# A change to a kernel

A Trainium2 kernel in Tile. Each change is traced through the code before it is run; then its result is given, and at the end why.

## The inputs

The reference program's inputs, by name, type and shape:

~~~text
x: float32 [4, 512, 512]
ctx_512: float32 [4, 512, 128]
L0_xattn_q_norm_w: float32 [512]
L0_xattn_k_norm_w: float32 [128]
L0_xattn_w_out: float32 [512, 512]
L0_ffn_W_router: float32 [512, 8]
L0_ffn_W_gate: float32 [512, 1376]
L0_ffn_W_up: float32 [512, 1376]
L0_ffn_W_down: float32 [1376, 512]
L0_ffn_sA_gate: float32 [512, 8]
L0_ffn_sB_gate: float32 [8, 1376]
L0_ffn_sA_up: float32 [512, 8]
L0_ffn_sB_up: float32 [8, 1376]
L0_ffn_sA_down: float32 [1376, 8]
L0_ffn_sB_down: float32 [8, 512]
L0_ffn_A_gate: float32 [8, 512, 8]
L0_ffn_B_gate: float32 [8, 8, 1376]
L0_ffn_A_up: float32 [8, 512, 8]
L0_ffn_B_up: float32 [8, 8, 1376]
L0_ffn_A_down: float32 [8, 1376, 8]
L0_ffn_B_down: float32 [8, 8, 512]
L0_ffn_expert_bias: float32 [8]
L1_xattn_W_k: float32 [128, 128]
L1_xattn_b_k: float32 [128]
L1_xattn_ln_gamma: float32 [512]
L1_xattn_ln_beta: float32 [512]
L1_ffn_router_w: float32 [64, 512]
L1_ffn_w_gate: float32 [64, 512, 192]
L1_ffn_w_up: float32 [64, 512, 192]
L1_ffn_w_down: float32 [64, 192, 512]
~~~

## The kernel

This version passes the check below. Parts that the changes do not touch are left out, as marked.

~~~python
import math
from contextlib import ExitStack
import concourse.bass as bass
import concourse.tile as tile
from concourse import mybir
from concourse.masks import make_causal_mask, make_identity
from concourse._compat import with_exitstack
F32 = mybir.dt.float32
F32R = mybir.dt.float32r
BF16 = mybir.dt.bfloat16
F16 = mybir.dt.float16
I32 = mybir.dt.int32
AF = mybir.ActivationFunctionType
ALU = mybir.AluOpType
AX = mybir.AxisListType
P = 128
B, T, C = 4, 512, 512
CK = 128
NT = B * T // P
TB = T // P
NC = C // P
NG, NN, HD = 4, 4, 32
NE0, RANK, DFF = 8, 8, 1376
RE = RANK * NE0 + RANK
FCH = [(f, min(P, DFF - f)) for f in range(0, DFF, P)]
NE, TOPK, F, CAP = 64, 8, 192, 128
ROWS = B * T + CAP
TINY = 2.0**-126
XE = C + NE
GROUPS = [(0, 1, 2), (3, 4, 5), (6, 7, 8), (9, 10)]
WA = 104
AHEAD, LEAST = 12, 12
RZ = P - RE
@with_exitstack
def kernel_body(ctx: ExitStack, tc: tile.TileContext, a: dict, out: bass.AP):
    nc = tc.nc
    pool = lambda name, bufs, **kw: tc.tile_pool(name=name, bufs=bufs, **kw)
    PSUM = bass.MemoryType.PSUM
    cst = ctx.enter_context(pool("cst", 1))
    sm = ctx.enter_context(pool("sm", 4))
    dram = ctx.enter_context(pool("dram", 1, space=bass.MemoryType.DRAM))
    ident = cst.tile([P, P], F32, name="ident")
    make_identity(nc, ident)
    nhalf = cst.tile([P, 8], F32, name="nhalf")
    nc.gpsimd.memset(nhalf, -0.5)
    def rpow(dst, src, eps):
        n = src.shape[1]
        e = sm.tile([P, 8], F32, tag="rpow", name="rpow")
        nc.vector.tensor_scalar(e[:, :n], src, eps, None, ALU.add)
        nc.gpsimd.tensor_tensor(dst, e[:, :n], nhalf[:, :n], ALU.pow)
    def moments(src, n=1):
        mv = sm.tile([P, n, 2], F32, tag=f"mv{n}", name="mv")
        for i, s in enumerate(src):
            st = sm.tile([P, 6], F32, tag="st", name="st")
            nc.vector.bn_stats(st, s)
            nc.vector.bn_aggr(mv[:, i, :], st)
        return mv
    def split(hi, lo, src):
        nc.scalar.copy(hi, src)
        nc.vector.tensor_tensor(lo, src, hi.bitcast(F32), ALU.subtract)
    def products(to, left, right, start, stop):
        pairs = ((0, 0), (0, 1), (1, 0))[: 2 * len(left) - 1]
        for k, (m, n) in enumerate(pairs):
            nc.tensor.matmul(to, left[m], right[n], start=start and k == 0, stop=stop and k == len(pairs) - 1)
    def spread(dst, src):
        if dst.shape[1] == 2:
            split(dst[:, 0], dst[:, 1], src)
        else:
            nc.scalar.copy(dst[:, 0], src)
    xd = [dram.tile([P, TB, C], F32, name=f"xd{b}") for b in range(B)]
    wr = ExitStack()
    wp = wr.enter_context(pool("wp", 1))
    at = ExitStack()
    ap = at.enter_context(pool("ap", 1, reuse_waits="tile"))
    pa = at.enter_context(pool("pa", 2, space=PSUM))
    PA_BUFS = {"s": 2, "st": 2, "av": 1, "den": 1, "tr": 2}
    def bank(tag):
        return pa.tile([P, 512], F32, tag=tag, name=f"ps_{tag}", bufs=PA_BUFS[tag])
    mask = ap.tile([P, 512], BF16, name="mask")
    nc.gpsimd.memset(mask[:, : 512 - P], 0.0)
    make_causal_mask(nc, mask[:, 512 - P :], mask_val=-1e30)
    identb = ap.tile([P, P], BF16, name="identb")
    nc.vector.tensor_copy(identb, ident)
    maskT = ap.tile([P, P], BF16, name="maskT")
# ... lines 85 to 88 left out
    sel = ap.tile([P, NG, HD], F32, name="sel")
# ... lines 90 to 92 left out
    rope = ap.tile([P, 2, TB, HD // 2], F32, name="rope")
    nc.sync.dma_start(rope, a["rope"].rearrange("s (i p) d -> p s i d", p=P))
    cos = ap.tile([P, TB, HD], F32, name="cos")
    sin = ap.tile([P, TB, HD], F32, name="sin")
# ... lines 97 to 100 left out
    qw = ap.tile([P, C], F32, name="qw")
    nc.gpsimd.dma_start(qw, a["L0_xattn_q_norm_w"].partition_broadcast(P))
    nc.vector.tensor_scalar(qw, qw, 1.0 / math.sqrt(HD), None, ALU.mult)
    kw = ap.tile([P, CK], F32, name="kw")
    nc.gpsimd.dma_start(kw, a["L0_xattn_k_norm_w"].partition_broadcast(P))
    def roped(dst, src, cs, sn, dims, eng):
        tmp = ap.tile([P, C], F32, tag="rtmp", name="rtmp")
        h2 = HD // 2
        s4 = src.rearrange("p (h s d) -> p h s d", s=2, d=h2)
        t4 = tmp.rearrange("p (h s d) -> p h s d", s=2, d=h2)
        for s in range(2):
            half = slice(s * h2, (s + 1) * h2)
            eng.tensor_tensor(dims(t4[:, :, s, :]), dims(s4[:, :, 1 - s, :]), sn(half), ALU.mult)
        view = lambda t: dims(t.rearrange("p (h d) -> p h d", d=HD))
        nc.vector.tensor_tensor(view(src), view(src), cs(slice(0, HD)), ALU.mult)
        nc.vector.tensor_tensor(dst, src, tmp, ALU.add)
    NH = NG * NN
    K4 = 3 * HD + 2
    state = {}
    k4s = [ap.tile([K4, NG, T], F32R, name=f"k4{i}") for i in range(2)]
    for k4 in k4s:
        nc.vector.memset(k4[3 * HD :].bitcast(F32), 1.0)
    def queries(b):
        eng = nc.gpsimd if b else nc.vector
        rows = slice(b * T, (b + 1) * T)
        x = ap.tile([P, TB, C], F32, tag="x", name="x", bufs=2)
        nc.sync.dma_start(x, a["x"][rows, :].rearrange("(i p) c -> p i c", p=P))
        ct = ap.tile([P, TB, CK], F32, tag="ct", name="ct", bufs=3)
        nc.sync.dma_start(ct, a["ctx_512"][rows, :].rearrange("(i p) c -> p i c", p=P))
        state[b] = {"ct": ct, "k4": k4s[b % 2], "qr": x}
        def keys():
            sq = ap.tile([P, TB, CK], F32, tag="sq", name="sq")
            nc.vector.tensor_tensor(sq, ct, ct, ALU.mult)
            rk = sm.tile([P, TB], F32, tag="rk", name="rk")
# ... lines 135 to 137 left out
            kn = ap.tile([P, TB, CK], F32, tag="sq", name="kn")
# ... lines 139 to 150 left out
        def keys_out():
# ... lines 152 to 155 left out
            kT = ap.tile([P, 2, T], F32R, tag="hl", name="kT", bufs=2)
            split(kT[:, 0], kT[:, 1], tr)
            side = dram.tile([NG, HD, 2, T], F32, tag="qside", name="kside", bufs=3)
# ... lines 159 to 163 left out
        def stats():
            mv = moments([x[:, i, :] for i in range(TB)], TB)
            rstd = sm.tile([P, TB], F32, tag="rstd4", name="rstd4")
            rpow(rstd, mv[:, :, 1], 1e-5)
            fac = sm.tile([P, TB], F32, tag="fac", name="fac")
            nc.vector.tensor_tensor(fac, rstd, rstd, ALU.mult)
            nc.vector.tensor_tensor(fac, fac, mv[:, :, 1], ALU.mult)
            rpow(fac, fac, 1e-5)
            nc.vector.tensor_tensor(fac, fac, rstd, ALU.mult)
            nb = sm.tile([P, TB], F32, tag="nb4", name="nb4")
            nc.vector.scalar_tensor_tensor(nb, mv[:, :, 0], -1.0, fac, ALU.mult, ALU.mult)
            state[b]["fac"], state[b]["nb"] = fac, nb
        def tile_(i):
            fac, nb = state[b]["fac"], state[b]["nb"]
            xq = x[:, i, :]
            nc.scalar.activation(xq, xq, AF.Identity, bias=nb[:, i : i + 1], scale=fac[:, i : i + 1])
            eng.tensor_tensor(xq, xq, qw, ALU.mult)
            roped(
                xq, xq,
                lambda half: cos[:, i, half].unsqueeze(1).to_broadcast([P, NH, half.stop - half.start]),
                lambda half: sin[:, i, half].unsqueeze(1).to_broadcast([P, NH, half.stop - half.start]),
                lambda t: t, eng,
            )
        return [stats, keys] + [lambda i=i: tile_(i) for i in range(TB)] + [keys_out]
    def turned_queries(b, g):
        qr = state[b]["qr"]
        tr = bank("tr")
        for i in range(TB):
            nc.tensor.transpose(tr[:, i * P : (i + 1) * P], qr[:, i, g * P : (g + 1) * P], ident)
        qT = ap.tile([P, 2, T], F32R, tag="hl", name="qT", bufs=2)
        split(qT[:, 0], qT[:, 1], tr)
        q4 = ap.tile([K4, NN, T], F32R, tag="q4", name="q4", bufs=4)
        side = dram.tile([NN, HD, 2, T], F32, tag="qside", name="qside", bufs=3)
        nc.sync.dma_start(side.rearrange("n d s t -> (n d) s t"), qT.bitcast(F32))
        for r, s in enumerate((0, 1, 0)):
            nc.sync.dma_start(q4[r * HD : (r + 1) * HD].bitcast(F32), side[:, :, s, :].rearrange("n d t -> d n t"))
        state[b, g] = {"q4": q4, "m": sm.tile([P, TB, NN], F32, tag="m", name="m"), "pt": {}, "sum": {}}
    def maxima(b, g, u):
# ... lines 202 to 213 left out
        for n, i in parts:
            w = (i + 1) * P
            junk = ap.tile([P, 512], BF16, tag="junk", name="junk", bufs=3)
# ... lines 217 to 221 left out
    def below(b, g):
        st = state[b, g]
        hl = sm.tile([P, TB, 2, NN], F32R, tag="mhl", name="mhl")
# ... lines 225 to 228 left out
        tr = bank("tr")
# ... lines 230 to 232 left out
        mT = ap.tile([2 * NN, T], F32R, tag="mT", name="mT", bufs=2)
# ... lines 234 to 239 left out
    def exponentials(b, g, u):
        st, k4 = state[b, g], state[b]["k4"]
        n = u // 5 * 2
        if u % 5 == 0:
            st["pt"][n // 2] = ap.tile([P, 2, 1280], F32, tag="pt", name="pt", bufs=4)
# ... lines 245 to 259 left out
        if u % 5 in (1, 4):
            tot = ap.tile([P, T - P], F32, tag="sum", name="sum", bufs=5)
            nc.gpsimd.tensor_tensor(tot, pt[:, n % 2, P:T], pt[:, n % 2, T : 2 * T - P], ALU.add)
            st["sum"][n] = tot
    def weighted(b, g, kc):
        st, sb = state[b, g], state[b]
        if kc == 0:
            st["av"] = bank("av")
        for n in range(NN):
            nc.tensor.matmul(
                st["av"][n * HD : (n + 1) * HD, kc * P :], sb["ct"][:, kc, g * HD : (g + 1) * HD],
                st["pt"][n // 2][:, n % 2, koff[kc] : koff[kc] + T - kc * P], start=kc == 0, stop=kc == TB - 1,
            )
        if kc == TB - 1:
            st["avs"] = ap.tile([P, T], F32, tag="avs", name="avs", bufs=4)
            nc.scalar.copy(st["avs"], st["av"])
    def summed(b, g, r):
        st, sb = state[b, g], state[b]
        if g == 0 and r == 0:
            sb["den"] = bank("den")
        lo, hi = r * P, T if r else P
        for n in range(NN):
            pt = st["pt"][n // 2][:, n % 2]
            by = st["sum"][n] if r == 1 else pt[:, koff[r] : koff[r] + hi - lo]
            nc.tensor.matmul(
                sb["den"][n * HD : (n + 1) * HD, lo:hi], sel[:, g, :], by,
                start=g == 0 and r == 0, stop=g == NG - 1 and r == TB - 1,
            )
    def inverses(b):
        sb = state[b]
        den = ap.tile([P, T], F32, tag="sq", name="dens")
        nc.scalar.copy(den, sb["den"])
        tr = bank("tr")
        for i in range(TB):
            nc.tensor.transpose(tr[:, i * P : (i + 1) * P], den[:, i * P : (i + 1) * P], ident)
        sb["inv"] = sm.tile([P, TB, NG, NN], F32, tag="inv", name="inv")
        nc.vector.reciprocal(
            sb["inv"], tr.rearrange("p (i n r) -> p i r n", i=TB, r=HD)[:, :, :NG, :]
        )
        sb["aT"] = ap.tile([P, 2, NG, T], F32R, tag="aT", name="aT")
    def scaled(b, g):
        sb = state[b]
        inv = ap.tile([P, TB, NN, HD], F32, tag="kr", name="inv")
        nc.scalar.copy(inv, sb["inv"][:, :, g, :].unsqueeze(3).to_broadcast([P, TB, NN, HD]))
        tr = bank("tr")
        for i in range(TB):
            nc.tensor.transpose(tr[:, i * P : (i + 1) * P], inv[:, i].rearrange("p n d -> p (n d)"), ident)
        avs = state[b, g]["avs"]
        nc.vector.tensor_tensor(avs, tr, avs, ALU.mult)
        split(sb["aT"][:, 0, g], sb["aT"][:, 1, g], avs)
    def output(b, i):
        aT = state[b]["aT"]
        x = ap.tile([P, C], F32, tag="xr", name="xr", bufs=2)
        nc.sync.dma_start(x, a["x"][b * T + i * P : b * T + (i + 1) * P, :])
        po = bank("tr")
        for g in range(NG):
            products(
                po, [aT[:, s, g, i * P : (i + 1) * P] for s in range(2)], [wo[:, s, g] for s in range(2)],
                g == 0, g == NG - 1,
            )
        nc.vector.tensor_tensor(x, po, x, ALU.add)
        nc.sync.dma_start(xd[b][:, i, :], x)
    A = wp.tile([P, 2, NC, WA + RE], F32R, name="A")
    bd = wp.tile([RE, 2, C], F32R, name="bd")
    def low_ranks():
        for c in range(0, NC, 2):
            raw = ap.tile([P, 2, WA + RE], F32, tag="kr", name="araw")
            nc.gpsimd.memset(raw[:, :, RE:96], 0.0)
            for lo, n, name in ((0, RE, "a_gate"), (96, NE0, "L0_ffn_W_router"), (WA, RE, "a_up")):
                nc.sync.dma_start(
                    raw[:, :, lo : lo + n], a[name][c * P : (c + 2) * P, :].rearrange("(c p) r -> p c r", p=P)
                )
            split(A[:, 0, c : c + 2], A[:, 1, c : c + 2], raw)
        raw = ap.tile([RE, C], F32, tag="kr", name="bdr")
        nc.sync.dma_start(raw, a["b_down"])
        split(bd[:, 0], bd[:, 1], raw)
    wo = ap.tile([P, 2, NG, C], F32R, name="wo")
    def out_weights(g):
        wor = ap.tile([P, C], F32, tag="xr", name="wor", bufs=2)
        nc.sync.dma_start(wor, a["w_out"][g * P : (g + 1) * P, :])
        split(wo[:, 0, g], wo[:, 1, g], wor)
    for part in queries(0):
        part()
    steps = [(b, g) for b in range(B) for g in range(NG)]
    SA = 2
    late, soon = [], []
    turned_queries(*steps[0])
    for k in range(-SA, len(steps) + 4):
# ... lines 348 to 352 left out
        if k == 0:
            low_ranks()
            for g in range(NG):
                out_weights(g)
        for u in range(10):
# ... lines 358 to 379 left out
    at.close()
    l1, l0 = ExitStack(), ExitStack()
    lc = l1.enter_context(pool("lc", 1, side="right", reuse_waits="tile"))
    odd = l1.enter_context(pool("odd", 1, side="right", reuse_waits="tile"))
    even = l0.enter_context(pool("even", 1, side="right", reuse_waits="tile"))
    lp = l0.enter_context(pool("lp", 1, side="right", reuse_waits="tile"))
    ps = ctx.enter_context(pool("ps", 2, space=PSUM, reuse_waits="tile"))
    ff = ExitStack()
    fp = ff.enter_context(pool("fp", 1, reuse_waits="tile"))
    PS_BUFS = {"gu": 3, "zd": 1, "po": 2, "l1": 2}
    def bank(tag):
        return ps.tile([P, 512], F32, tag=tag, name=f"ps_{tag}", bufs=PS_BUFS[tag])
    def transposed(dst, src, tag):
        tr = bank(tag)
        for c in range(NC):
            nc.tensor.transpose(tr[:, c * P : (c + 1) * P], src[:, c * P : (c + 1) * P], ident)
        spread(dst, tr.rearrange("p (c t) -> p c t", t=P))
    eb = fp.tile([P, NE0], F32, name="eb")
    nc.gpsimd.dma_start(eb, a["L0_ffn_expert_bias"].partition_broadcast(P))
    lower = fp.tile([P, NE0, NE0], F32, name="lower")
    nc.gpsimd.memset(lower, 0.0)
    for e in range(1, NE0):
        nc.gpsimd.memset(lower[:, e, :e], 1.0)
    wscr = [dram.tile([P, 2, 2, NC, P], F32R, name=f"wscr{j}") for j in range(len(FCH))]
    bscr = [dram.tile([P, 2, 2, P], F32R, name=f"bscr{j}") for j in range(len(FCH))]
    dscr = [dram.tile([P, 2, C + RE], F32R, name=f"dscr{j}") for j in range(len(FCH))]
    raws = {}
    def raw_tile(j):
        raws[j] = lp.tile([P, TB * XE], F32, tag="xe", name="raw") if j % 2 else lp.tile([P, 2 * NC * T], F32, tag="lT", name="raw")
    def wide(b, j):
        f, n = FCH[j]
        w = fp.tile([P, 2, 2, NC, P], F32R, tag="w", name="w", bufs=2)
        bw = fp.tile([P, 2, 2, P], F32R, tag="bw", name="bw", bufs=2)
        if b == 0:
            raw = raws[j][:, : 2 * NC * P].rearrange("p (k c f) -> p k c f", k=2, c=NC)
            for k, name in enumerate(("L0_ffn_W_gate", "L0_ffn_W_up")):
                nc.sync.dma_start(
                    raw[:, k, :, :n], a[name][:, f : f + n].rearrange("(c p) f -> p c f", p=P)
                )
            for k in range(2):
                split(w[:, 0, k, :, :n], w[:, 1, k, :, :n], raw[:, k, :, :n])
            nc.sync.dma_start(wscr[j].bitcast(F32)[:, :, :, :, :n], w.bitcast(F32)[:, :, :, :, :n])
        else:
            nc.sync.dma_start(w.bitcast(F32)[:, :, :, :, :n], wscr[j].bitcast(F32)[:, :, :, :, :n])
        bwf = bw.bitcast(F32)
        k1 = 2 * RE - RZ
        if b == 0:
            raw = fp.tile([RE, 2, P], F32, tag="braw", name="braw", bufs=2)
            for k, name in enumerate(("b_gate", "b_up")):
                nc.sync.dma_start(raw[:, k, :n], a[name][:, f : f + n])
            split(bw[:RE, :, 0, :n], bw[:RE, :, 1, :n], raw[:, :, :n])
            nc.sync.dma_start(bwf[RE:, :, 0, :n], bwf[:RZ, :, 0, :n])
            nc.sync.dma_start(bwf[RE:k1, :, 1, :n], bwf[RZ:RE, :, 0, :n])
            nc.sync.dma_start(bscr[j].bitcast(F32)[:k1, :, :, :n], bwf[:k1, :, :, :n])
            nc.sync.dma_start(bscr[j].bitcast(F32)[k1:, :, 0, :n], bwf[k1:, :, 0, :n])
        else:
            nc.sync.dma_start(bwf[:k1, :, :, :n], bscr[j].bitcast(F32)[:k1, :, :, :n])
            nc.sync.dma_start(bwf[k1:, :, 0, :n], bscr[j].bitcast(F32)[k1:, :, 0, :n])
        return w, bw
    def down(b, j):
        f, n = FCH[j]
        d = fp.tile([P, 2, C + RE], F32R, tag="d", name="d", bufs=4)
        if b == 0:
            raw = raws[j][:, 2 * NC * P : 2 * NC * P + C + RE]
            nc.sync.dma_start(raw[:n, :C], a["L0_ffn_W_down"][f : f + n, :])
            nc.sync.dma_start(raw[:n, C:], a["a_down"][f : f + n, :])
            split(d[:n, 0], d[:n, 1], raw[:n])
            nc.sync.dma_start(dscr[j].bitcast(F32)[:n], d.bitcast(F32)[:n])
        else:
            nc.sync.dma_start(d.bitcast(F32)[:n], dscr[j].bitcast(F32)[:n])
        return d
    def normed(b):
        x = (odd if b % 2 else even).tile([P, TB, C], F32, tag="x", name="x")
        nc.scalar.dma_start(x, xd[b])
        hT = fp.tile([P, 2, NC, T], F32R, tag="hT", name="hT")
        mv = moments([x[:, i, :] for i in range(TB)], TB)
        r = sm.tile([P, TB], F32, tag="rstd4", name="rstd4")
        rpow(r, mv[:, :, 1], 1e-5)
        for i in range(TB):
            h = lp.tile([P, C], F32, tag="h", name="h", bufs=4)
            nc.vector.tensor_scalar(h, x[:, i, :], mv[:, i, 0:1], r[:, i : i + 1], ALU.subtract, ALU.mult)
            transposed(hT[:, :, :, i * P : (i + 1) * P], h, "l1")
        return x, hT
    def ranks(lgT):
        lg = bank("zd")
        for i in range(TB):
            nc.tensor.transpose(
                lg[:, i * NE0 : (i + 1) * NE0], lgT[96:WA, i * P : (i + 1) * P], ident[96:WA, 96:WA]
            )
        shape = [P, TB * NE0, NE0]
        s = sm.tile([P, TB, NE0], F32, tag="s", name="s")
        nc.scalar.activation(s.rearrange("p i e -> p (i e)"), lg[:, : TB * NE0], AF.Sigmoid)
        bi = sm.tile([P, TB, NE0], F32, tag="bi", name="bi")
        nc.vector.tensor_tensor(bi, s, eb.unsqueeze(1).to_broadcast([P, TB, NE0]), ALU.add)
        gt = fp.tile(shape, F32, tag="gt", name="gt")
        eq = fp.tile(shape, F32, tag="eq", name="eq")
        for i in range(TB):
            rs = slice(i * NE0, (i + 1) * NE0)
            other = bi[:, i, :].unsqueeze(1).to_broadcast([P, NE0, NE0])
            own = bi[:, i, :].unsqueeze(2).to_broadcast([P, NE0, NE0])
            nc.vector.tensor_tensor(gt[:, rs, :], other, own, ALU.is_gt)
            nc.vector.tensor_tensor(eq[:, rs, :], other, own, ALU.is_equal)
            nc.vector.tensor_tensor(eq[:, rs, :], eq[:, rs, :], lower, ALU.mult)
        nc.vector.tensor_tensor(gt, gt, eq, ALU.add)
        w = sm.tile([P, TB, NE0], F32, tag="w", name="w")
        wf = w.rearrange("p i e -> p (i e)")
        nc.vector.tensor_reduce(wf, gt, AX.X, ALU.add)
        nc.vector.scalar_tensor_tensor(
            wf, wf, 1.5, s.rearrange("p i e -> p (i e)"), ALU.is_lt, ALU.mult
        )
        den = sm.tile([P, TB], F32, tag="den", name="den")
        nc.vector.tensor_reduce(den, w, AX.X, ALU.add)
        nc.vector.tensor_scalar(den, den, 1e-8, None, ALU.add)
        nc.vector.reciprocal(den, den)
        we = fp.tile([P, TB, RE], F32, tag="we", name="we")
        nc.gpsimd.memset(we[:, :, RE - RANK :], 1.0 / RANK)
        tr = bank("zd")
        for i in range(TB):
            nc.vector.tensor_scalar(w[:, i, :], w[:, i, :], den[:, i : i + 1], 1.0 / RANK, ALU.mult, ALU.mult)
            nc.vector.tensor_copy(
                we[:, i, : RE - RANK].rearrange("p (e r) -> p e r", r=RANK),
                w[:, i, :].unsqueeze(2).to_broadcast([P, NE0, RANK]),
            )
            nc.tensor.transpose(tr[:RE, i * P : (i + 1) * P], we[:, i, :], ident)
        wT = fp.tile([RE, T], F32, tag="wT", name="wT")
        nc.scalar.copy(wT, tr[:RE, :])
        return wT
    def feed_forward(b, x, hT):
        zs = []
        for lo, hi in ((0, WA), (WA, WA + RE)):
            z = bank("gu")
            for c in range(NC):
                products(
                    z[: hi - lo, :], [A[:, k, c, lo:hi] for k in range(2)], [hT[:, k, c, :] for k in range(2)],
                    c == 0, c == NC - 1,
                )
            zs.append(z)
        lgT = fp.tile([WA, T], F32, tag="lgT", name="lgT")
        nc.scalar.copy(lgT[96:WA, :], zs[0][96:WA, :])
        wT = ranks(lgT)
        z0 = fp.tile([P, 2, T], F32R, tag="z0", name="z0")
        z1 = fp.tile([P, 2, T], F32R, tag="z1", name="z1")
        zl = fp.tile([RE, 2, T], F32R, tag="zl", name="zl")
        for k in range(2):
            zf = fp.tile([RE, T], F32, tag="zf", name="zf")
            nc.vector.tensor_tensor(zf, zs[k][:RE, :], wT, ALU.mult)
            split(z0[:RE, k], zl[:, k], zf)
            nc.scalar.copy(z1[:RE, k], zf)
        nc.scalar.dma_start(z0.bitcast(F32)[RE:], zl.bitcast(F32)[:RZ])
        k1 = 2 * RE - RZ
        nc.scalar.dma_start(z1.bitcast(F32)[RE:k1], zl.bitcast(F32)[RZ:])
        zd = bank("zd")
        last = len(FCH) - 1
        for group in GROUPS:
            hids, ds = {}, {}
            for j in group:
# ... lines 536 to 551 left out
                sg = fp.tile([P, T], F32, tag="sg", name="sg", bufs=2)
                nc.scalar.activation(sg[:n, :], gu[0][:n, :], AF.Silu)
                nc.vector.tensor_tensor(sg[:n, :], gu[1][:n, :], sg[:n, :], ALU.mult)
                hid = fp.tile([P, 2, T], F32R, tag="hid", name="hid", bufs=4)
# ... lines 556 to 561 left out
            if last in group:
                zf = fp.tile([RE, T], F32, tag="zf", name="zf")
                nc.vector.tensor_tensor(zf, zd[:RE, :], wT, ALU.mult)
                zw = fp.tile([RE, 2, T], F32R, tag="zw", name="zw")
                split(zw[:, 0], zw[:, 1], zf)
            for i in range(TB):
                ts = slice(i * P, (i + 1) * P)
                po = bank("po")
                for j in group:
# ... lines 571 to 578 left out
    def loaded(shape, src, name):
        raw = lc.tile(shape, F32, name=name)
        nc.scalar.dma_start(raw, src)
        return raw
    def halves(raw, shape, name):
        t = lc.tile([shape[0], 2] + shape[1:], F32R, name=name)
        split(t[:, 0], t[:, 1], raw)
        return t
# ... lines 587 to 591 left out
    gam = lc.tile([P, T], F32, name="gam")
    nc.gpsimd.dma_start(gam, a["L1_xattn_ln_gamma"].partition_broadcast(P))
    nc.vector.tensor_scalar(gam, gam, -1.0, None, ALU.mult)
    bet = lc.tile([P, T], F32, name="bet")
    nc.gpsimd.dma_start(bet, a["L1_xattn_ln_beta"].partition_broadcast(P))
    nc.vector.tensor_scalar(bet, bet, -1.0, None, ALU.mult)
    def counted(shape, pattern, base, mult, name, dtype=F32):
        i = lp.tile(shape, I32, tag="cnt_i", name="cnt_i")
        nc.gpsimd.iota(i, pattern=pattern, base=base, channel_multiplier=mult)
        t = lc.tile(shape, dtype, name=name)
        nc.vector.tensor_copy(t, i)
        return t
# ... lines 604 to 608 left out
    ones = lc.tile([P, P], BF16, name="ones")
    nc.gpsimd.memset(ones, 1.0)
    upto = lc.tile([P, P], BF16, name="upto")
# ... lines 612 to 614 left out
    count = lc.tile([P, NE], BF16, name="count")
    nc.gpsimd.memset(count, 0.0)
    got = lc.tile([CAP, NE], F32, name="got")
    nc.gpsimd.memset(got, 0.0)
    table = dram.tile([ROWS, XE], F32, name="table")
    zero = lp.tile([P, TB, XE], F32, tag="xe", name="zero")
# ... lines 621 to 623 left out
    def layer1(b, x):
        alone = b == B - 1
        tag = (lambda t: t) if alone else (lambda t: "l1")
        kinds, dtype = (1, F32) if alone else (2, F32R)
# ... lines 628 to 633 left out
        cb = lp.tile([P, TB, CK], F32, tag="cb", name="cb")
        nc.scalar.dma_start(cb, a["ctx_512"][rows, :].rearrange("(i p) c -> p i c", p=P))
        tr = bank("l1")
        for i in range(TB):
            nc.tensor.transpose(tr[:, i * P : (i + 1) * P], cb[:, i, :], ident)
        cT = lp.tile([CK, kinds, T], dtype, tag="cT", name="cT")
# ... lines 640 to 642 left out
        kvf = lp.tile([CK, 1, T], F32, tag="kvf", name="kvf")
        nc.scalar.activation(kvf[:, 0], pk, AF.Identity, bias=bcol)
        kvT = kvf
        if not alone:
            kvT = lp.tile([CK, 2, T], F32R, tag="kvT", name="kvT")
            spread(kvT, kvf[:, 0])
        tr = bank("l1")
        for i in range(TB):
            nc.tensor.transpose(tr[:, i * P : (i + 1) * P], kvf[:, 0, i * P : (i + 1) * P], ident)
        kv = lp.tile([P, kinds, TB, CK], dtype, tag="kv", name="kv")
        spread(kv, tr.rearrange("p (i d) -> p i d", d=CK))
        hT = lp.tile([P, kinds, NC, T], dtype, tag="lT", name="lT")
        oT = lp.tile([CK, kinds, T], dtype, tag="cT", name="oT")
        xe = lp.tile([P, TB, XE], F32, tag="xe", name="xe")
        sims, slots = {}, {}
        def normal(ts, to):
            n = len(ts)
            mv = moments([x[:, i, :] for i in ts], n)
            r = sm.tile([P, n], F32, tag="rstd4", name="rstd4")
            rpow(r, mv[:, :, 1], 1e-5)
            if alone:
                nb = sm.tile([P, n], F32, tag="nb4", name="nb4")
                nc.vector.scalar_tensor_tensor(nb, mv[:, :, 0], -1.0, r, ALU.mult, ALU.mult)
            for k, i in enumerate(ts):
                h = to(i)
                if alone:
                    nc.scalar.activation(
                        h, x[:, i, :], AF.Identity, bias=nb[:, k : k + 1], scale=r[:, k : k + 1]
                    )
                else:
                    nc.vector.tensor_scalar(
                        h, x[:, i, :], mv[:, k, 0:1], r[:, k : k + 1], ALU.subtract, ALU.mult
                    )
                transposed(hT[:, :, :, i * P : (i + 1) * P], h, "l1")
        def rows_in(ts):
            normal(ts, lambda i: lp.tile([P, C], F32, tag="h", name="h", bufs=4))
        def valued(ts):
            po, cs = bank(tag("po")), cols(ts)
            for c in range(NC):
                products(
                    po[:, cs], of_kinds(lambda s: kv[:, s, c]), of_kinds(lambda s: hT[:, s, c, cs]),
                    c == 0, c == NC - 1,
                )
            if alone:
                nc.scalar.mul(oT[:, 0, cs], po[:, cs], C ** -0.5)
            else:
                of = lp.tile([CK, T], F32, tag="kvf", name="of")
                nc.scalar.mul(of, po, C ** -0.5)
                spread(oT, of)
        def compared(ts):
            for i in ts:
                sims[i] = bank(tag("gu"))
                products(
                    sims[i], of_kinds(lambda s: oT[:, s, i * P : (i + 1) * P]), of_kinds(lambda s: kvT[:, s]),
                    True, True,
                )
            return [sims[i] for i in ts]
        def attended(ts):
            for i in range(0, len(ts), 2):
# ... lines 702 to 704 left out
                r = sm.tile([P, n], F32, tag="rstd2", name="rstd2")
                rpow(r, mv[:, :, 1], 1e-6)
                nb = sm.tile([P, n], F32, tag="nb2", name="nb2")
                nc.vector.scalar_tensor_tensor(nb, mv[:, :, 0], -1.0, r, ALU.mult, ALU.mult)
                ss = {}
                for k, i in enumerate(two):
                    ss[i] = s = lp.tile([P, T], F32, tag="h", name="s", bufs=4)
                    nc.scalar.activation(s, sims[i], AF.Identity, bias=nb[:, k : k + 1], scale=r[:, k : k + 1])
                mx = sm.tile([P, n], F32, tag="mx", name="mx")
                tot = sm.tile([P, n], F32, tag="tot", name="tot")
# ... lines 715 to 730 left out
        def rows_out(ts):
            normal(ts, lambda i: xe[:, i, :C])
        def chosen(ts):
# ... lines 734 to 742 left out
            else:
# ... lines 744 to 749 left out
                lgT = lp.tile([NE, T], F32, tag="kvf", name="lgT")
# ... lines 751 to 753 left out
            lg = lg[:, : n * NE].rearrange("p (i e) -> p i e", e=NE)
            wide4 = lambda t: t.unsqueeze(2).to_broadcast([P, n, NE])
            mx = sm.tile([P, n], F32, tag="mx4", name="mx4")
            nc.vector.tensor_reduce(mx, lg, AX.X, ALU.max)
            pe = lp.tile([P, n, NE], F32, tag="pe", name="pe", bufs=2)
            nc.vector.tensor_tensor(pe, lg, wide4(mx), ALU.subtract)
            nc.scalar.activation(pe, pe, AF.Exp)
            tot = sm.tile([P, n], F32, tag="tot4", name="tot4")
            nc.vector.tensor_reduce(tot, pe, AX.X, ALU.add)
            nc.vector.reciprocal(tot, tot)
            nc.vector.tensor_tensor(pe, pe, wide4(tot), ALU.mult)
            nc.vector.scalar_tensor_tensor(pe, pe, TINY, pe, ALU.is_ge, ALU.mult)
            m8 = sm.tile([P, n, TOPK], F32, tag="m8", name="m8")
            rest = lp.tile([P, n, NE], F32, tag="rest", name="rest", bufs=2)
            for i in range(n):
                nc.vector.max(m8[:, i, :], pe[:, i, :])
                nc.vector.match_replace(rest[:, i, :], m8[:, i, :], pe[:, i, :], -1.0)
            ch = lp.tile([P, n, NE], BF16, tag="ch", name="ch", bufs=2)
            nc.vector.tensor_scalar(ch, rest, 0.0, None, ALU.is_lt)
            pos = bank(tag("po"))
            for i in range(n):
                p = pos[:, i * NE : (i + 1) * NE]
# ... lines 776 to 779 left out
            den = sm.tile([P, n], F32, tag="den4", name="den4")
# ... lines 781 to 784 left out
            key = lp.tile([P, n, NE], F32, tag="key", name="key")
# ... lines 786 to 789 left out
            k8 = sm.tile([P, n, TOPK], F32, tag="k8", name="k8")
            for i in range(n):
                nc.vector.max(k8[:, i, :], key[:, i, :])
            e8 = sm.tile([P, n, TOPK], F32, tag="e8", name="e8")
            nc.vector.tensor_scalar(e8, k8, 100.5, 1.0 / 256, ALU.subtract, ALU.mult)
            nc.vector.tensor_scalar(e8, e8, 1.5 * 2.0**23, 1.5 * 2.0**23, ALU.add, ALU.subtract)
            p8 = sm.tile([P, n, TOPK], F32, tag="p8", name="p8")
# ... lines 797 to 805 left out
        def placed(ts):
# ... lines 807 to 810 left out
            for k, i in enumerate(ts):
                of_expert = lp.tile([P, TOPK, NE], F16, tag="of_expert", name="of_expert", bufs=2)
                at_slot = lp.tile([P, TOPK, CAP], F16, tag="at_slot", name="at_slot", bufs=2)
                nc.vector.tensor_tensor(
                    of_expert, e8[:, k, :].unsqueeze(2).to_broadcast([P, TOPK, NE]),
                    iotae.unsqueeze(1).to_broadcast([P, TOPK, NE]), ALU.is_equal,
                )
                nc.scalar.mul(of_expert, of_expert, tok1[:, b * TB + i : b * TB + i + 1])
# ... lines 819 to 832 left out
    FH = F // 2
    def weights(e, after=None):
        g = mw.tile([P, NC, F], F32, tag="g", name="g")
        if after is not None:
            with tc.issue_after(after.ins):
                nc.gpsimd.memset(g[:1, 0, :1], 0.0)
        u = mw.tile([P, NC, F], F32, tag="u", name="u")
        d = mw.tile([FH, 2, C], F32, tag="d", name="d")
        first = nc.sync.dma_start(g, a["L1_ffn_w_gate"][e].rearrange("(p c) f -> p c f", c=NC))
        with tc.issue_after(first.ins):
            nc.sync.dma_start(u, a["L1_ffn_w_up"][e].rearrange("(p c) f -> p c f", c=NC))
            nc.sync.dma_start(d, a["L1_ffn_w_down"][e].rearrange("(c p) o -> p c o", c=2))
        return g, u, d
    xh = normed(0)
    for b in range(B):
        feed_forward(b, *xh)
        x = xh[0]
        if b + 1 < B:
            xh = normed(b + 1)
        else:
            for stack in (ff, wr, l0):
                stack.close()
            lp = l1.enter_context(pool("lp3", 1, side="right", reuse_waits="tile"))
            mw = ctx.enter_context(pool("mw", AHEAD, reuse_waits="tile"))
            ws = [weights(e) for e in range(AHEAD)]
        layer1(b, x)
    fill = sm.tile([CAP, NE], F32, tag="fill", name="fill", bufs=1)
    nc.vector.tensor_scalar(fill, got, 0.5, empty, ALU.is_lt, ALU.mult)
    idx = cst.tile([CAP, NE], I32, name="idx")
    nc.vector.scalar_tensor_tensor(idx, got, -1.0, fill, ALU.add, ALU.add)
    l1.close()
    mo = ctx.enter_context(pool("mo", 2, side="right", reuse_waits="tile"))
    def gather(e):
        xg = mo.tile([CAP, XE], F32, tag="xg", name="xg", bufs=6)
        nc.gpsimd.indirect_dma_start(
            out=xg, out_offset=None, in_=table,
            in_offset=bass.IndirectOffsetOnAxis(ap=idx[:, e : e + 1], axis=0),
        )
        return xg
    def wide_halves(gu):
        w = [mo.tile([P, 2, NC, F], F32R, tag=f"w{s}", name=f"w{s}", bufs=3) for s in range(2)]
        for k in range(2):
            split(w[0][:, k], w[1][:, k], gu[k])
        return w
    def turned(xg):
        tr = bank("l1")
        xv = xg[:, :C].rearrange("s (p c) -> s c p", c=NC)
        for c in range(NC):
            nc.tensor.transpose(tr[:, c * P : (c + 1) * P], xv[:, c, :], ident)
        xT = mo.tile([P, 2, NC, CAP], F32R, tag="xT", name="xT", bufs=3)
        split(xT[:, 0], xT[:, 1], tr.rearrange("p (c s) -> p c s", s=CAP))
        return xT
    def hidden(xT, w):
        m = bank("gu")[:, : 2 * F].rearrange("s (k f) -> s k f", f=F)
        for c in range(NC):
            products(m, [xT[:, s, c] for s in range(2)], [t[:, :, c, :] for t in w], c == 0, c == NC - 1)
        h = mo.tile([CAP, F], F32, tag="hm", name="hm", bufs=3)
        nc.scalar.activation(h, m[:, 0], AF.Silu)
        nc.vector.tensor_tensor(h, m[:, 1], h, ALU.mult)
        return h
    def turned_hidden(h):
        tr = bank("zd")
        for c in range(2):
            nc.tensor.transpose(tr[:FH, c * P : (c + 1) * P], h[:, c * FH : (c + 1) * FH], ident)
        hT = mo.tile([FH, 2, CAP], F32, tag="hmT", name="hmT", bufs=3)
        nc.scalar.copy(hT, tr[:FH, : 2 * CAP].rearrange("p (c s) -> p c s", s=CAP))
        return hT
    def result(e, xg, hT, d):
        po = bank("po")
        for c in range(2):
            nc.tensor.matmul(po, hT[:, c], d[:, c], start=c == 0, stop=c == 1)
        y = mo.tile([CAP, C], F32, tag="y", name="y", bufs=5)
        nc.scalar.mul(y, po, xg[:, C + e : C + e + 1])
        return nc.gpsimd.indirect_dma_start(
            out=out, out_offset=bass.IndirectOffsetOnAxis(ap=idx[:, e : e + 1], axis=0),
            in_=y, in_offset=None, compute_op=ALU.add,
        )
    xg, xT, w, h, hT = ({} for _ in range(5))
# ... lines 911 to 924 left out
_INS = [
# ... lines 926 to 930 left out
def kernel(**inputs):
# ... lines 932 to 942 left out
    for n in ("gate", "up", "down"):
        A, Bm = v[f"L0_ffn_A_{n}"], v[f"L0_ffn_B_{n}"]
        A = A.transpose(1, 0, 2).reshape(A.shape[1], NE0 * RANK)
# ... lines 946 to 952 left out
    for name in _INS:
        x = np.ascontiguousarray(v[name])
        arrays[f"in_{name}_dram"] = x
        args[name] = nc.dram_tensor(f"in_{name}_dram", x.shape, _mybir.dt.from_np(x.dtype), kind="ExternalInput").ap()
    o = nc.dram_tensor("out_0_dram", (ROWS, C), F32, kind="ExternalOutput").ap()
# ... lines 958 to 962 left out
~~~

## The check

Each version is built for the chip and then run in the instruction-level simulator with its race detector on. The run must end, and the outputs must be finite and agree with the reference within bounds. A version can fail by a data race, a semaphore race, a deadlock, NaN or inf, wrong values, a read of memory that it has not written, or a refusal by the build. The simulator fills memory that was never written with NaN and refuses most reads of bytes that still belong to an earlier tile. Tile gives a tile its slot at its first write; tiles of one tag take their slots in the order in which the code first writes them, while other ready work may be reordered; a deadlock over slots is found when the kernel is built.

## Change 1, to the kernel above

~~~diff
--- before.py
+++ after.py
@@ -29,7 +29,8 @@
 XE = C + NE
 GROUPS = [(0, 1, 2), (3, 4, 5), (6, 7, 8), (9, 10)]
 WA = 104
-AHEAD, LEAST = 12, 12
+AHEAD, LEAST = 12, 8
+HUGE = 3e38
 RZ = P - RE
 @with_exitstack
 def kernel_body(ctx: ExitStack, tc: tile.TileContext, a: dict, out: bass.AP):
@@ -314,7 +315,7 @@
         po = bank("tr")
         for g in range(NG):
             products(
-                po, [aT[:, s, g, i * P : (i + 1) * P] for s in range(2)], [wo[:, s, g] for s in range(2)],
+                po, [aT[:, s, g, i * P : (i + 1) * P] for s in range(2)], [wo[0][:, s, g] for s in range(2)],
                 g == 0, g == NG - 1,
             )
         nc.vector.tensor_tensor(x, po, x, ALU.add)
@@ -333,11 +334,13 @@
         raw = ap.tile([RE, C], F32, tag="kr", name="bdr")
         nc.sync.dma_start(raw, a["b_down"])
         split(bd[:, 0], bd[:, 1], raw)
-    wo = ap.tile([P, 2, NG, C], F32R, name="wo")
+    wo = []
     def out_weights(g):
+        if not wo:
+            wo.append(ap.tile([P, 2, NG, C], F32R, name="wo"))
         wor = ap.tile([P, C], F32, tag="xr", name="wor", bufs=2)
         nc.sync.dma_start(wor, a["w_out"][g * P : (g + 1) * P, :])
-        split(wo[:, 0, g], wo[:, 1, g], wor)
+        split(wo[0][:, 0, g], wo[0][:, 1, g], wor)
     for part in queries(0):
         part()
     steps = [(b, g) for b in range(B) for g in range(NG)]
@@ -350,7 +353,7 @@
             soon = queries(steps[m][0] + 1)
         if m + 1 < len(steps):
             turned_queries(*steps[m + 1])
-        if k == 0:
+        if k == 1:
             low_ranks()
             for g in range(NG):
                 out_weights(g)
@@ -381,14 +384,15 @@
     l1, l0 = ExitStack(), ExitStack()
     lc = l1.enter_context(pool("lc", 1, side="right", reuse_waits="tile"))
     odd = l1.enter_context(pool("odd", 1, side="right", reuse_waits="tile"))
+    lp = l0.enter_context(pool("lp", 1, side="right", reuse_waits="tile"))
     even = l0.enter_context(pool("even", 1, side="right", reuse_waits="tile"))
-    lp = l0.enter_context(pool("lp", 1, side="right", reuse_waits="tile"))
+    po_ = ctx.enter_context(pool("po", 2, space=PSUM, reuse_waits="tile"))
     ps = ctx.enter_context(pool("ps", 2, space=PSUM, reuse_waits="tile"))
     ff = ExitStack()
     fp = ff.enter_context(pool("fp", 1, reuse_waits="tile"))
     PS_BUFS = {"gu": 3, "zd": 1, "po": 2, "l1": 2}
     def bank(tag):
-        return ps.tile([P, 512], F32, tag=tag, name=f"ps_{tag}", bufs=PS_BUFS[tag])
+        return (po_ if tag == "po" else ps).tile([P, 512], F32, tag=tag, name=f"ps_{tag}", bufs=PS_BUFS[tag])
     def transposed(dst, src, tag):
         tr = bank(tag)
         for c in range(NC):
@@ -396,16 +400,15 @@
         spread(dst, tr.rearrange("p (c t) -> p c t", t=P))
     eb = fp.tile([P, NE0], F32, name="eb")
     nc.gpsimd.dma_start(eb, a["L0_ffn_expert_bias"].partition_broadcast(P))
-    lower = fp.tile([P, NE0, NE0], F32, name="lower")
-    nc.gpsimd.memset(lower, 0.0)
-    for e in range(1, NE0):
-        nc.gpsimd.memset(lower[:, e, :e], 1.0)
+    top = fp.tile([P, TB, TOPK], F32, name="top")
+    nc.gpsimd.memset(top, HUGE)
     wscr = [dram.tile([P, 2, 2, NC, P], F32R, name=f"wscr{j}") for j in range(len(FCH))]
     bscr = [dram.tile([P, 2, 2, P], F32R, name=f"bscr{j}") for j in range(len(FCH))]
     dscr = [dram.tile([P, 2, C + RE], F32R, name=f"dscr{j}") for j in range(len(FCH))]
     raws = {}
     def raw_tile(j):
-        raws[j] = lp.tile([P, TB * XE], F32, tag="xe", name="raw") if j % 2 else lp.tile([P, 2 * NC * T], F32, tag="lT", name="raw")
+        shape, tag = ([P, TB * XE], "xe") if j % 2 or j in GROUPS[-1] else ([P, 2 * NC * T], "hT1")
+        raws[j] = lp.tile(shape, F32, tag=tag, name="raw")
     def wide(b, j):
         f, n = FCH[j]
         w = fp.tile([P, 2, 2, NC, P], F32R, tag="w", name="w", bufs=2)
@@ -451,86 +454,76 @@
     def normed(b):
         x = (odd if b % 2 else even).tile([P, TB, C], F32, tag="x", name="x")
         nc.scalar.dma_start(x, xd[b])
-        hT = fp.tile([P, 2, NC, T], F32R, tag="hT", name="hT")
+        hT = lp.tile([P, 2, NC, T], F32R, tag=f"hT{b % 2}", name="hT")
         mv = moments([x[:, i, :] for i in range(TB)], TB)
         r = sm.tile([P, TB], F32, tag="rstd4", name="rstd4")
         rpow(r, mv[:, :, 1], 1e-5)
         for i in range(TB):
-            h = lp.tile([P, C], F32, tag="h", name="h", bufs=4)
+            h = lp.tile([P, C], F32, tag="h", name="h", bufs=3)
             nc.vector.tensor_scalar(h, x[:, i, :], mv[:, i, 0:1], r[:, i : i + 1], ALU.subtract, ALU.mult)
             transposed(hT[:, :, :, i * P : (i + 1) * P], h, "l1")
-        return x, hT
+        zc = fp.tile([WA, 2, T], F32, tag="zc", name="zc")
+        for k, (lo, hi) in enumerate(((0, WA), (WA, WA + RE))):
+            z = bank("gu")
+            for c in range(NC):
+                products(
+                    z[: hi - lo, :], [A[:, s, c, lo:hi] for s in range(2)], [hT[:, s, c, :] for s in range(2)],
+                    c == 0, c == NC - 1,
+                )
+            nc.scalar.copy(zc[: hi - lo, k], z[: hi - lo, :])
+        wT = ranks(zc[96:, 0])
+        z0 = fp.tile([P, 2, T], F32R, tag="z0", name="z0", bufs=2)
+        z1 = fp.tile([P, 2, T], F32R, tag="z1", name="z1", bufs=2)
+        zl = fp.tile([RE, 2, T], F32R, tag="zl", name="zl")
+        for k in range(2):
+            nc.vector.tensor_tensor(zc[:RE, k], zc[:RE, k], wT, ALU.mult)
+            split(z0[:RE, k], zl[:, k], zc[:RE, k])
+            nc.scalar.copy(z1[:RE, k], zc[:RE, k])
+        nc.scalar.dma_start(z0.bitcast(F32)[RE:], zl.bitcast(F32)[:RZ])
+        nc.scalar.dma_start(z1.bitcast(F32)[RE : 2 * RE - RZ], zl.bitcast(F32)[RZ:])
+        return x, hT, z0, z1, wT
     def ranks(lgT):
-        lg = bank("zd")
+        lg = bank("l1")
         for i in range(TB):
             nc.tensor.transpose(
-                lg[:, i * NE0 : (i + 1) * NE0], lgT[96:WA, i * P : (i + 1) * P], ident[96:WA, 96:WA]
-            )
-        shape = [P, TB * NE0, NE0]
+                lg[:, i * NE0 : (i + 1) * NE0], lgT[:, i * P : (i + 1) * P], ident[96:WA, 96:WA]
+            )
         s = sm.tile([P, TB, NE0], F32, tag="s", name="s")
         nc.scalar.activation(s.rearrange("p i e -> p (i e)"), lg[:, : TB * NE0], AF.Sigmoid)
         bi = sm.tile([P, TB, NE0], F32, tag="bi", name="bi")
         nc.vector.tensor_tensor(bi, s, eb.unsqueeze(1).to_broadcast([P, TB, NE0]), ALU.add)
-        gt = fp.tile(shape, F32, tag="gt", name="gt")
-        eq = fp.tile(shape, F32, tag="eq", name="eq")
-        for i in range(TB):
-            rs = slice(i * NE0, (i + 1) * NE0)
-            other = bi[:, i, :].unsqueeze(1).to_broadcast([P, NE0, NE0])
-            own = bi[:, i, :].unsqueeze(2).to_broadcast([P, NE0, NE0])
-            nc.vector.tensor_tensor(gt[:, rs, :], other, own, ALU.is_gt)
-            nc.vector.tensor_tensor(eq[:, rs, :], other, own, ALU.is_equal)
-            nc.vector.tensor_tensor(eq[:, rs, :], eq[:, rs, :], lower, ALU.mult)
-        nc.vector.tensor_tensor(gt, gt, eq, ALU.add)
+        m8 = sm.tile([P, TB, TOPK], F32, tag="m8", name="m8")
+        for i in range(TB):
+            nc.vector.max(m8[:, i, :], bi[:, i, :])
+        nc.vector.tensor_copy(top[:, :, :2], m8[:, :, :2])
+        for i in range(TB):
+            nc.vector.match_replace(bi[:, i, :], top[:, i, :], bi[:, i, :], HUGE)
         w = sm.tile([P, TB, NE0], F32, tag="w", name="w")
-        wf = w.rearrange("p i e -> p (i e)")
-        nc.vector.tensor_reduce(wf, gt, AX.X, ALU.add)
-        nc.vector.scalar_tensor_tensor(
-            wf, wf, 1.5, s.rearrange("p i e -> p (i e)"), ALU.is_lt, ALU.mult
-        )
+        nc.vector.scalar_tensor_tensor(w, bi, HUGE, s, ALU.is_ge, ALU.mult)
         den = sm.tile([P, TB], F32, tag="den", name="den")
         nc.vector.tensor_reduce(den, w, AX.X, ALU.add)
-        nc.vector.tensor_scalar(den, den, 1e-8, None, ALU.add)
+        nc.vector.tensor_scalar(den, den, 1e-8, RANK, ALU.add, ALU.mult)
         nc.vector.reciprocal(den, den)
         we = fp.tile([P, TB, RE], F32, tag="we", name="we")
         nc.gpsimd.memset(we[:, :, RE - RANK :], 1.0 / RANK)
-        tr = bank("zd")
-        for i in range(TB):
-            nc.vector.tensor_scalar(w[:, i, :], w[:, i, :], den[:, i : i + 1], 1.0 / RANK, ALU.mult, ALU.mult)
-            nc.vector.tensor_copy(
-                we[:, i, : RE - RANK].rearrange("p (e r) -> p e r", r=RANK),
-                w[:, i, :].unsqueeze(2).to_broadcast([P, NE0, RANK]),
-            )
+        shape = [P, TB, NE0, RANK]
+        nc.vector.tensor_tensor(
+            we[:, :, : RE - RANK].rearrange("p i (e r) -> p i e r", r=RANK), w.unsqueeze(3).to_broadcast(shape),
+            den.unsqueeze(2).unsqueeze(3).to_broadcast(shape), ALU.mult,
+        )
+        tr = bank("l1")
+        for i in range(TB):
             nc.tensor.transpose(tr[:RE, i * P : (i + 1) * P], we[:, i, :], ident)
-        wT = fp.tile([RE, T], F32, tag="wT", name="wT")
+        wT = fp.tile([RE, T], F32, tag="wT", name="wT", bufs=2)
         nc.scalar.copy(wT, tr[:RE, :])
         return wT
-    def feed_forward(b, x, hT):
-        zs = []
-        for lo, hi in ((0, WA), (WA, WA + RE)):
-            z = bank("gu")
-            for c in range(NC):
-                products(
-                    z[: hi - lo, :], [A[:, k, c, lo:hi] for k in range(2)], [hT[:, k, c, :] for k in range(2)],
-                    c == 0, c == NC - 1,
-                )
-            zs.append(z)
-        lgT = fp.tile([WA, T], F32, tag="lgT", name="lgT")
-        nc.scalar.copy(lgT[96:WA, :], zs[0][96:WA, :])
-        wT = ranks(lgT)
-        z0 = fp.tile([P, 2, T], F32R, tag="z0", name="z0")
-        z1 = fp.tile([P, 2, T], F32R, tag="z1", name="z1")
-        zl = fp.tile([RE, 2, T], F32R, tag="zl", name="zl")
-        for k in range(2):
-            zf = fp.tile([RE, T], F32, tag="zf", name="zf")
-            nc.vector.tensor_tensor(zf, zs[k][:RE, :], wT, ALU.mult)
-            split(z0[:RE, k], zl[:, k], zf)
-            nc.scalar.copy(z1[:RE, k], zf)
-        nc.scalar.dma_start(z0.bitcast(F32)[RE:], zl.bitcast(F32)[:RZ])
+    def feed_forward(b, x, hT, z0, z1, wT, between):
         k1 = 2 * RE - RZ
-        nc.scalar.dma_start(z1.bitcast(F32)[RE:k1], zl.bitcast(F32)[RZ:])
         zd = bank("zd")
         last = len(FCH) - 1
         for group in GROUPS:
+            if last in group:
+                between()
             hids, ds = {}, {}
             for j in group:
                 n = FCH[j][1]
@@ -562,7 +555,7 @@
             if last in group:
                 zf = fp.tile([RE, T], F32, tag="zf", name="zf")
                 nc.vector.tensor_tensor(zf, zd[:RE, :], wT, ALU.mult)
-                zw = fp.tile([RE, 2, T], F32R, tag="zw", name="zw")
+                zw = fp.tile([RE, 2, T], F32R, tag="zl", name="zw")
                 split(zw[:, 0], zw[:, 1], zf)
             for i in range(TB):
                 ts = slice(i * P, (i + 1) * P)
@@ -651,7 +644,7 @@
             nc.tensor.transpose(tr[:, i * P : (i + 1) * P], kvf[:, 0, i * P : (i + 1) * P], ident)
         kv = lp.tile([P, kinds, TB, CK], dtype, tag="kv", name="kv")
         spread(kv, tr.rearrange("p (i d) -> p i d", d=CK))
-        hT = lp.tile([P, kinds, NC, T], dtype, tag="lT", name="lT")
+        hT = lp.tile([P, kinds, NC, T], dtype, tag=f"hT{b % 2}", name="lT")
         oT = lp.tile([CK, kinds, T], dtype, tag="cT", name="oT")
         xe = lp.tile([P, TB, XE], F32, tag="xe", name="xe")
         sims, slots = {}, {}
@@ -675,7 +668,7 @@
                     )
                 transposed(hT[:, :, :, i * P : (i + 1) * P], h, "l1")
         def rows_in(ts):
-            normal(ts, lambda i: lp.tile([P, C], F32, tag="h", name="h", bufs=4))
+            normal(ts, lambda i: lp.tile([P, C], F32, tag="h", name="h", bufs=3))
         def valued(ts):
             po, cs = bank(tag("po")), cols(ts)
             for c in range(NC):
@@ -708,7 +701,7 @@
                 nc.vector.scalar_tensor_tensor(nb, mv[:, :, 0], -1.0, r, ALU.mult, ALU.mult)
                 ss = {}
                 for k, i in enumerate(two):
-                    ss[i] = s = lp.tile([P, T], F32, tag="h", name="s", bufs=4)
+                    ss[i] = s = lp.tile([P, T], F32, tag="h", name="s", bufs=3)
                     nc.scalar.activation(s, sims[i], AF.Identity, bias=nb[:, k : k + 1], scale=r[:, k : k + 1])
                 mx = sm.tile([P, n], F32, tag="mx", name="mx")
                 tot = sm.tile([P, n], F32, tag="tot", name="tot")
@@ -755,7 +748,7 @@
             wide4 = lambda t: t.unsqueeze(2).to_broadcast([P, n, NE])
             mx = sm.tile([P, n], F32, tag="mx4", name="mx4")
             nc.vector.tensor_reduce(mx, lg, AX.X, ALU.max)
-            pe = lp.tile([P, n, NE], F32, tag="pe", name="pe", bufs=2)
+            pe = lp.tile([P, n, NE], F32, tag="pe", name="pe", bufs=1 + alone)
             nc.vector.tensor_tensor(pe, lg, wide4(mx), ALU.subtract)
             nc.scalar.activation(pe, pe, AF.Exp)
             tot = sm.tile([P, n], F32, tag="tot4", name="tot4")
@@ -764,11 +757,11 @@
             nc.vector.tensor_tensor(pe, pe, wide4(tot), ALU.mult)
             nc.vector.scalar_tensor_tensor(pe, pe, TINY, pe, ALU.is_ge, ALU.mult)
             m8 = sm.tile([P, n, TOPK], F32, tag="m8", name="m8")
-            rest = lp.tile([P, n, NE], F32, tag="rest", name="rest", bufs=2)
+            rest = lp.tile([P, n, NE], F32, tag="rest", name="rest", bufs=1 + alone)
             for i in range(n):
                 nc.vector.max(m8[:, i, :], pe[:, i, :])
                 nc.vector.match_replace(rest[:, i, :], m8[:, i, :], pe[:, i, :], -1.0)
-            ch = lp.tile([P, n, NE], BF16, tag="ch", name="ch", bufs=2)
+            ch = lp.tile([P, n, NE], BF16, tag="ch", name="ch", bufs=1 + alone)
             nc.vector.tensor_scalar(ch, rest, 0.0, None, ALU.is_lt)
             pos = bank(tag("po"))
             for i in range(n):
@@ -810,7 +803,7 @@
             put = slots["put"]
             for k, i in enumerate(ts):
                 of_expert = lp.tile([P, TOPK, NE], F16, tag="of_expert", name="of_expert", bufs=2)
-                at_slot = lp.tile([P, TOPK, CAP], F16, tag="at_slot", name="at_slot", bufs=2)
+                at_slot = lp.tile([P, TOPK, CAP], F16, tag="at_slot", name="at_slot", bufs=1 + alone)
                 nc.vector.tensor_tensor(
                     of_expert, e8[:, k, :].unsqueeze(2).to_broadcast([P, TOPK, NE]),
                     iotae.unsqueeze(1).to_broadcast([P, TOPK, NE]), ALU.is_equal,
@@ -843,13 +836,14 @@
             nc.sync.dma_start(u, a["L1_ffn_w_up"][e].rearrange("(p c) f -> p c f", c=NC))
             nc.sync.dma_start(d, a["L1_ffn_w_down"][e].rearrange("(c p) o -> p c o", c=2))
         return g, u, d
-    xh = normed(0)
+    started = {0: normed(0)}
+    def start(b):
+        if b < B:
+            started[b] = normed(b)
     for b in range(B):
-        feed_forward(b, *xh)
-        x = xh[0]
-        if b + 1 < B:
-            xh = normed(b + 1)
-        else:
+        x = started[b][0]
+        feed_forward(b, *started[b], lambda: start(b + 1))
+        if b + 1 == B:
             for stack in (ff, wr, l0):
                 stack.close()
             lp = l1.enter_context(pool("lp3", 1, side="right", reuse_waits="tile"))
~~~

### Trace

1. Hunks in order.
- Constants: `LEAST` 12 to 8, `HUGE = 3e38` new.
- `wo` becomes a list filled on the first `out_weights`; `output` reads `wo[0]`.
- `low_ranks` and `out_weights` move from `k == 0` to `k == 1`.
- `lp` opens before `even`; tag `po` moves to a PSUM pool `po_`.
- `lower` goes, `top` [128,4,8] comes. `raw_tile` uses tags `hT1` and `xe`.
- `normed`: hT moves to `lp` tags `hT0`/`hT1`; the low-rank products and `ranks` move in. New `zc`; `z0`, `z1`, `wT` get two slots.
- `ranks`: banks `l1` instead of `zd`; top two by `max` and `match_replace`; one broadcast multiply.
- `feed_forward` takes `between` and calls it before the last group; `zw` takes tag `zl`.
- `layer1`: hT tag by parity; `h` 4 to 3; `pe`, `rest`, `ch`, `at_slot` get `1 + alone` slots.
- Main loop: `start(b + 1)` through `between`.

2. Is `wo[0]` filled before `output` reads it? `out_weights(0)` appends at k = 1. `output` reads `aT`, which `inverses(b)` makes after all four groups of den are summed, the last of them group 3. With `steps` holding four groups per batch, batch 0 cannot reach this before its step 3. The lines that place these calls are partly left out, but `den` stops only at `g == NG - 1`. `A` and `bd` are read after `at.close()`. The staging tags `kr` and `xr` hold tiles consumed by their own `split`, so the later place keeps no slot.

3. PSUM count: `ps` now holds gu 3, zd 1, l1 2, six banks; `po_` holds two. The total is eight, as the Trainium skill's PSUM page gives per partition. Attention's eight banks (2+2+1+1+2) are in `pa`, opened on `at`, which `at.close()` ends before.

4. Does `between` need a bank that `feed_forward` holds? `zd = bank("zd")` is open across groups with one buffer. `ranks` formerly asked for `zd` twice, which would now wait on an accumulation still to be finished. Both requests now say `bank("l1")`. The two `z` take `gu`; the gate and up banks of the previous group are consumed by `Silu` and the multiply written before `between()`. Each `z` is freed by its copy to `zc`. No bank cycle arises here, and an open accumulation in zd shares no bank with these matmuls.

5. hT slots by hand, one slot per tag.
- `normed(0)` writes `hT0`. ff(0): raws 0, 2, 4, 6, 8 use `hT1`; 1, 3, 5, 7 use `xe`.
- Before group (9, 10), `normed(1)` writes `hT1`. Would raw 10 then claim `hT1` while hT of batch 1 still has readers in ff(1)? `j in GROUPS[-1]` sends it to `xe`, after raw 9, which only its splits read. This assumes `raw_tile(j)` is called in its own group; the call is in left-out lines.
- layer1(0) takes `hT0` after ff(0) has read it. ff(1) reads `hT1`; `normed(2)` writes `hT0` after layer1(0). layer1(1) takes `hT1`, then `normed(3)` does in ff(2).
- layer1(2) takes `hT0`. After ff(3), l0 closes and layer1(3) takes `hT1` in `lp3`.
Every old tile's readers are coded before the next first write.

6. Raw extent: `xe` has 4*576 = 2304 elements; the furthest slice ends at 1024 + 512 + 72 = 1608. `hT1` has 4096. Both fit.

7. x tiles: `normed(2)` writes `even` within ff(1), after layer1(0) read x of batch 0. `normed(3)` writes `odd` within ff(2), after layer1(1). `started[b][0]` keeps the right x, and `start(4)` does nothing.

8. Slots of z0, z1, wT: `normed(b+1)` writes them while group (9, 10) of batch b still reads its own. Two slots each hold exactly b and b+1; b+2 comes in ff(b+1), after ff(b). `zl` has one: zl(b+1) is read by the splits' subtraction and two DMAs, then zw(b) takes it, then zl(b+2) after zw(b)'s matmuls. The order is consistent.

9. Is all of `zc` that is read written? For k = 0, 104 rows are written; columns 72 to 95 of A came from zeroed `raw`. For k = 1, 72 rows; reads are `zc[:RE, k]` and `zc[96:, 0]`. The transposes use `lgT` at partitions 96–103 with `ident[96:WA, 96:WA]`, the same start. z1's copy ends at 2*72-56 = 88, taking zl rows 56–71, 16 rows. Good.

10. New ranking values. `max` gives eight sorted values over eight experts. `top` keeps `HUGE` in entries 2–7, from the one memset, and `[:, :, :2]` is rewritten each time. `match_replace` turns the two largest of bi into `HUGE`. Could a `HUGE` entry hit something else? Only an element already `HUGE`, left the same. Output and input are the same region element for element, not shifted. `HUGE` lies under the fp32 maximum, and the vector page says an immediate is fp32, so memset, replacement and `is_ge` round alike. Then w = (bi >= HUGE)*s. The old rule was count of greater plus earlier equals below 1.5: also two, earlier index first on a tie.

11. Normalisation: (sum + 1e-8)*8, reciprocal, times w: same as w/(sum)/8. The multiply has three free dimensions per operand; output steps are 72, 8, 1, with broadcasts of step 0, all SBUF from partition 0. The old `reciprocal` in `inverses` already has such a rank. `we[:, :, 64:]` is memset apart. `RANK` is an integer given as a scalar; its exact value 8 is representable.

12. Tag `m8` in `sm` is now shared with `chosen`: the same [128,4,8] or smaller, four slots, all read near their writes.

13. Reduced slots. `chosen` for batches not alone appears to run over all four tiles at once, so one `pe`, `rest`, `ch` is first rewritten in the next batch. `h` at three: `normal` consumes one at a time, `attended` keeps two. `at_slot` at one is safe if each iteration's reader precedes the next write; those lines are left out.

14. Space per partition, from visible changes: lp gains 16 KiB (second hT) and loses h 2, pe 1, rest 1, ch 0.5, at_slot 2: +9.5 KiB. fp loses hT 16, lower 0.25, gt and eq 2, lgT 2, zw 4; gains zc 4, z0 and z1 8, wT 2, top 0.125: about -10.1 KiB. The sum shrinks slightly. lp3 shrinks by one `h`.

15. `LEAST = 8` is read only in left-out lines around the expert loop; its effect cannot be traced. The pool order `lp`, `even` closes together with l0, and `lp3` opens after.

16. Weighing: no fault followed from the printed lines. The riskiest new access is `normed(b+1)` inside ff(b), writing `hT1` where raw 8 was and while `zd` is open; `j in GROUPS[-1]` with tag `xe`, and `bank("l1")` in `ranks`, close it. What remains is `LEAST` and `at_slot` in unseen lines, where a slot deadlock is conceivable. The forecast is a pass.

Verdict before the run: it passes the check (chance of passing: 77 in 100).

### Result

The version passed the check.

## Why change 1 passed

A near version deadlocked:

~~~text
DeadlockException: Deadlock detected!
Tile x_6071 (needed by I-6072, InstDMACopy from kernel.py::456) is waiting for a slot of tag 'x' (without tag= or offset=, a tile's tag is its name) of pool 'even' (bufs=1); all of that tag's slots are held by x_4015.
Tile x_7249 (needed by I-7250, InstDMACopy from kernel.py::456) is waiting for a slot of tag 'x' (without tag= or offset=, a tile's tag is its name) of pool 'odd' (bufs=1); all of that tag's slots are held by x_4857.
Tile raw_5054 (needed by I-5057, InstDMACopy from kernel.py::419) is waiting for a slot of tag 'hT1' of pool 'lp' (bufs=1); all of that tag's slots are held by hT_4859.
[cut]
~~~

From that version to this one:

~~~diff
--- before.py
+++ after.py
@@ -408,5 +408,5 @@
     raws = {}
     def raw_tile(j):
-        shape, tag = ([P, TB * XE], "xe") if j % 2 else ([P, 2 * NC * T], "hT1")
+        shape, tag = ([P, TB * XE], "xe") if j % 2 or j in GROUPS[-1] else ([P, 2 * NC * T], "hT1")
         raws[j] = lp.tile(shape, F32, tag=tag, name="raw")
     def wide(b, j):
~~~

The easiest break was slot `hT1`, which has one buffer in `lp`. In ff(0), raws 0, 2, 4, 6 and 8 use it. Then `between()` runs `normed(1)`, whose `hT` takes it and is needed until ff(1). Raw 10 belongs to the group (9, 10), written after that point.

`j in GROUPS[-1]` sends raw 10 to `xe`. That slot's previous tile, raw 9, is read only by the splits of ff(0).

The near version lacked only that condition, so raw 10, being even, asked for `hT1`. Its message says `raw_5054` waits while `hT_4859` holds the slot; that these are raw 10 and the `hT` of `normed(1)` is likely, not named. The cycle closes in code: ff(1) loads `w` for j = 10 from `wscr[j]`, which ff(0) fills from the split of raw 10. The `hT` is kept for ff(1), and ff(1) waits for raw 10. The `x` waits on `even` and `odd` are probably later consequences.

The rule is the slot rule stated with the check: a slot is given at first write, in code order within a tag. The deadlock is found while building, so that version gives nothing for a chip.

The trace in hindsight. Step 5 decided it, running the `hT1` slot to raw 10 and closing on `j in GROUPS[-1]`; the near version's message confirms that line.

Step 8 is false in "zl(b+1) is read by the splits' subtraction": `split` writes `lo`, here `zl`, with that subtraction, and reads `hi`, here `z0`. The two DMAs are its readers. The slot order still holds.

The space figures recount: +9.5 KiB in `lp`, -10.125 KiB in `fp`. Steps 5 (where `raw_tile` is called), 13 (tiles per `chosen`, `at_slot`) and 15 (`LEAST`) rested on left-out lines; the pass settles the slot deadlock doubt of step 16 for this build.

To carry over. When work for the next batch is moved ahead of the last group of the current one, list each single-slot tag that the moved code writes, and check that no later tile of the current batch asks for that tag while the moved tile is still kept for the next batch; `zw` may follow `zl` in one slot because the two DMAs that read `zl` do not wait for the next batch.
